# A change to a kernel

A Trainium2 kernel in Tile for eight cores. Each change is traced through the code before it is run; then its result is given, and at the end why.

## The reference

~~~python
import numpy as np
import jax
import jax.numpy as jnp
def _softmax(x, axis=-1):
    return jax.nn.softmax(x, axis=axis)
def _gelu(x):
    return jax.nn.gelu(x, approximate=True)
def _silu(x):
    return jax.nn.silu(x)
def _sigmoid(x):
    return jax.nn.sigmoid(x)
def _layernorm(x, axis=-1, eps=1e-05):
    m = jnp.mean(x, axis=axis, keepdims=True)
    v = jnp.var(x, axis=axis, keepdims=True)
    return (x - m) / jnp.sqrt(v + eps)
def _scatter_add(tgt, idx, src, axis=0):
    return tgt.at[idx].add(src)
def _segment_sum(src, seg, n):
    return jax.ops.segment_sum(src, seg, n)
kernel_name = 'mk_seq_preln_d1_jaxref_r8_780300'
def setup_float32(seed: int=0):
    np.random.seed(seed)
    _w = jnp.asarray
    def _L0_attn_setup():
        import jax, jax.numpy as jnp
        import numpy as np
        NUM_HEADS = 16
        def _l2_normalize_complex(z):
            n = jnp.sqrt(jnp.sum(jnp.abs(z) ** 2, axis=-1, keepdims=True))
            return z / n
        key = jax.random.key(0)
        k1, k2, k3, k4 = jax.random.split(key, 4)
        B, S, D = (4, 512, 256)
        scale = 1.0 / np.sqrt(D)
        return {'x': jax.random.normal(k1, (B, S, D), dtype=jnp.float32), 'W_q': jax.random.normal(k2, (D, D), dtype=jnp.float32) * scale, 'W_kv': jax.random.normal(k3, (D, D), dtype=jnp.float32) * scale, 'W_o': jax.random.normal(k4, (D, D), dtype=jnp.float32) * scale}
    _L0_attn_in = _L0_attn_setup()
    def _L0_ffn_setup():
        import jax, jax.numpy as jnp
        import numpy as np
        B_, S, D = (2, 256, 256)
        F_ = 1024
        R = 16
        H = 16
        HD = D // H
        MOD_SCALE = 0.1
        EPS = 1e-06
        def _rmsnorm(x, w):
            v = jnp.mean(x * x, axis=-1, keepdims=True)
            return x * jax.lax.rsqrt(v + EPS) * w
        def _attention(x, Wq, Wk, Wv, Wo):
            b, s, d = x.shape
            q = (x @ Wq.T).reshape(b, s, H, HD)
            k = (x @ Wk.T).reshape(b, s, H, HD)
            v = (x @ Wv.T).reshape(b, s, H, HD)
            scores = jnp.einsum('bqhd,bkhd->bhqk', q, k) / np.sqrt(HD).astype(np.float32)
            causal = jnp.tril(jnp.ones((s, s), bool))
            scores = jnp.where(causal, scores, jnp.finfo(scores.dtype).min)
            probs = jax.nn.softmax(scores, axis=-1)
            out = jnp.einsum('bhqk,bkhd->bqhd', probs, v).reshape(b, s, d)
            return out @ Wo.T
        key = jax.random.key(0)
        ks = jax.random.split(key, 12)
        sd = 0.02
        return {'hidden_states': jax.random.normal(ks[0], (B_, S, D), jnp.float32), 'ln1_w': jnp.ones((D,), jnp.float32), 'ln2_w': jnp.ones((D,), jnp.float32), 'Wq': jax.random.normal(ks[1], (D, D), jnp.float32) * sd, 'Wk': jax.random.normal(ks[2], (D, D), jnp.float32) * sd, 'Wv': jax.random.normal(ks[3], (D, D), jnp.float32) * sd, 'Wo': jax.random.normal(ks[4], (D, D), jnp.float32) * sd, 'A': jax.random.normal(ks[5], (D, R), jnp.float32) * (0.01 / np.sqrt(D)), 'B': jax.random.normal(ks[6], (R, F_), jnp.float32) * (0.01 / np.sqrt(R)), 'W_in_base': jax.random.normal(ks[7], (F_, D), jnp.float32) * sd, 'W_up_base': jax.random.normal(ks[8], (F_, D), jnp.float32) * sd, 'W_down': jax.random.normal(ks[9], (D, F_), jnp.float32) * sd}
    _L0_ffn_in = _L0_ffn_setup()
    _d = {'L0_attn_x': _L0_attn_in['x'], 'L0_attn_W_q': _L0_attn_in['W_q'], 'L0_attn_W_kv': _L0_attn_in['W_kv'], 'L0_attn_W_o': _L0_attn_in['W_o'], 'L0_ffn_ln1_w': _L0_ffn_in['ln1_w'], 'L0_ffn_ln2_w': _L0_ffn_in['ln2_w'], 'L0_ffn_Wq': _L0_ffn_in['Wq'], 'L0_ffn_Wk': _L0_ffn_in['Wk'], 'L0_ffn_Wv': _L0_ffn_in['Wv'], 'L0_ffn_Wo': _L0_ffn_in['Wo'], 'L0_ffn_A': _L0_ffn_in['A'], 'L0_ffn_B': _L0_ffn_in['B'], 'L0_ffn_W_in_base': _L0_ffn_in['W_in_base'], 'L0_ffn_W_up_base': _L0_ffn_in['W_up_base'], 'L0_ffn_W_down': _L0_ffn_in['W_down']}
    _x0 = _d['L0_attn_x']
    _d['L0_attn_x'] = jax.random.normal(jax.random.fold_in(jax.random.key(0), 1), (1, 1024, 256), dtype=_x0.dtype)
    del _x0
    return _d
def reference_float32(L0_attn_x, L0_attn_W_q, L0_attn_W_kv, L0_attn_W_o, L0_ffn_ln1_w, L0_ffn_ln2_w, L0_ffn_Wq, L0_ffn_Wk, L0_ffn_Wv, L0_ffn_Wo, L0_ffn_A, L0_ffn_B, L0_ffn_W_in_base, L0_ffn_W_up_base, L0_ffn_W_down):
    def _L0_attn_ref(x, W_q, W_kv, W_o):
        import jax, jax.numpy as jnp
        import numpy as np
        NUM_HEADS = 16
        def _l2_normalize_complex(z):
            n = jnp.sqrt(jnp.sum(jnp.abs(z) ** 2, axis=-1, keepdims=True))
            return z / n
        B, S, D = x.shape
        H = NUM_HEADS
        hd = D // H
        q = (x @ W_q.T).reshape(B, S, H, hd)
        kv = (x @ W_kv.T).reshape(B, S, H, hd)
        qf = jnp.fft.fft(q, axis=-1)
        kvf = jnp.fft.fft(kv, axis=-1)
        qf = _l2_normalize_complex(qf)
        kvf = _l2_normalize_complex(kvf)
        kvf = jnp.cumsum(kvf, axis=1)
        qv = qf * kvf
        values_hat = jnp.fft.ifft(qv, axis=-1).real.astype(x.dtype)
        values_hat = values_hat.reshape(B, S, D)
        return values_hat @ W_o.T
    def _L0_ffn_ref(hidden_states, ln1_w, ln2_w, Wq, Wk, Wv, Wo, A, B, W_in_base, W_up_base, W_down):
        import jax, jax.numpy as jnp
        import numpy as np
        B_, S, D = (2, 256, 256)
        F_ = 1024
        R = 16
        H = 16
        HD = D // H
        MOD_SCALE = 0.1
        EPS = 1e-06
        def _rmsnorm(x, w):
            v = jnp.mean(x * x, axis=-1, keepdims=True)
            return x * jax.lax.rsqrt(v + EPS) * w
        def _attention(x, Wq, Wk, Wv, Wo):
            b, s, d = x.shape
            q = (x @ Wq.T).reshape(b, s, H, HD)
            k = (x @ Wk.T).reshape(b, s, H, HD)
            v = (x @ Wv.T).reshape(b, s, H, HD)
            scores = jnp.einsum('bqhd,bkhd->bhqk', q, k) / np.sqrt(HD).astype(np.float32)
            causal = jnp.tril(jnp.ones((s, s), bool))
            scores = jnp.where(causal, scores, jnp.finfo(scores.dtype).min)
            probs = jax.nn.softmax(scores, axis=-1)
            out = jnp.einsum('bhqk,bkhd->bqhd', probs, v).reshape(b, s, d)
            return out @ Wo.T
        residual = hidden_states
        x = _rmsnorm(hidden_states, ln1_w)
        attn = _attention(x, Wq, Wk, Wv, Wo)
        mod = MOD_SCALE * jnp.tanh(attn @ A)
        h = _rmsnorm(residual, ln2_w)
        gate_pre = h @ W_in_base.T + mod * (h @ A) @ B
        gate = jax.nn.silu(gate_pre)
        up = h @ W_up_base.T
        mlp_out = gate * up @ W_down.T
        return residual + mlp_out
    x = L0_attn_x
    x = x + _L0_attn_ref(_layernorm(x, axis=-1), L0_attn_W_q, L0_attn_W_kv, L0_attn_W_o)
    x = x + _L0_ffn_ref(_layernorm(x, axis=-1), L0_ffn_ln1_w, L0_ffn_ln2_w, L0_ffn_Wq, L0_ffn_Wk, L0_ffn_Wv, L0_ffn_Wo, L0_ffn_A, L0_ffn_B, L0_ffn_W_in_base, L0_ffn_W_up_base, L0_ffn_W_down)
    return x
_drawn_inputs = setup_float32
def setup_float32(seed=0):
    import zlib
    import numpy as np
    out = dict(_drawn_inputs(seed))
    spreads = {'L0_ffn_ln1_w': (1.0, 0.6), 'L0_ffn_ln2_w': (1.0, 0.6)}
    factors = {'L0_ffn_Wq': 64.0,
     'L0_ffn_Wk': 64.0,
     'L0_ffn_Wv': 64.0,
     'L0_ffn_Wo': 64.0,
     'L0_ffn_A': 64.0,
     'L0_ffn_B': 64.0,
     'L0_ffn_W_in_base': 3.098,
     'L0_ffn_W_up_base': 3.048,
     'L0_ffn_W_down': 3.063}
    for name, (base, spread) in spreads.items():
        noise = np.random.default_rng([zlib.crc32(name.encode()), seed]).standard_normal(out[name].shape)
        drawn = base * np.exp(spread * noise) if base else spread * noise
        out[name] = jnp.asarray(drawn.astype(out[name].dtype))
    for name, factor in factors.items():
        out[name] = (out[name] * factor).astype(out[name].dtype)
    return out
def setup_inputs():
    return {k: jnp.asarray(v).astype(jnp.bfloat16) for k, v in setup_float32(0).items()}
def reference(**inputs):
    out = reference_float32(**{k: v.astype(jnp.float32) for k, v in inputs.items()})
    return jax.tree.map(lambda v: v.astype(jnp.bfloat16), out)
~~~

## The kernel

This version passes the check below.

~~~python
import numpy as np
import ml_dtypes
from concourse import mybir
import concourse.bass as bass
AF = mybir.ActivationFunctionType
AL = mybir.AluOpType
AX = mybir.AxisListType
BF = mybir.dt.bfloat16
F32 = mybir.dt.float32
EN = mybir.EngineType
NEG = -1.0e30
ONES2 = 1.0019378662109375
ALL8 = ("core_a", "core_b", "hbm")
def input_shard_spec():
    return {"L0_attn_x": (None, ALL8, None)}
def _constants():
    j = np.arange(8)
    d = np.arange(16)
    c = np.cos(2 * np.pi * np.outer(d, j) / 16)
    s = np.sin(2 * np.pi * np.outer(d, j) / 16)
    alt = (-1.0) ** d
    dre, dim = c / 4.0, -s / 4.0
    dim[:, 0] = alt / 4.0
    ga1, ga2, gb = c / 8.0, -c / 8.0, -s / 8.0
    ga1[:, 0] = 1.0 / 16
    ga2[:, 0] = alt / 16
    gb[:, 0] = 0.0
    e8 = np.eye(8)
    dft = np.concatenate([np.kron(e8, dre), np.kron(e8, dim)], 1)
    inv = np.concatenate([np.kron(e8, ga1), np.kron(e8, ga2), np.kron(e8, gb)], 1)
    w = np.array([1.0] + [2.0] * 7)
    ss = np.kron(np.eye(16), np.outer(w, np.ones(8)))
    ident = np.eye(128)
    i = np.arange(128)
    mask = np.where(i[None, :] <= i[:, None], 0.0, NEG)
    def halves(m):
        h = m.reshape(2, 64, 128).transpose(1, 0, 2).reshape(64, 256)
        return np.concatenate([h, h], 0)
    bdm = (i[:, None] // 16 == np.arange(8)[None, :]).astype(float)
    crit = np.concatenate([dft, ident, ss], 1)
    rest = np.concatenate([inv, halves(ident), halves(mask), bdm], 1)
    before = (np.arange(8)[None, :] < np.arange(8)[:, None]).astype(np.float32)
    before = np.ascontiguousarray(np.broadcast_to(before[:, None, :], (8, 128, 8)))
    return crit.astype(ml_dtypes.bfloat16), rest.astype(ml_dtypes.bfloat16), before
def kernel(tc, ins, outs):
    nc = tc.nc
    out = outs[0]
    crit_np, rest_np, before_np = _constants()
    crit_d = nc.inline_tensor(crit_np, name="c_crit")
    rest_d = nc.inline_tensor(rest_np, name="c_rest")
    before_d = nc.inline_tensor(before_np, name="c_before")
    groups = [list(range(8))]
    mm = nc.tensor.matmul
    with tc.sbuf_pool(name="sb", bufs=1) as sb, tc.psum_pool(name="ps", bufs=1) as ps:
        uid = [0]
        def psum(tag, shape, dt=F32):
            uid[0] += 1
            return ps.tile(shape, dt, name=f"{tag}{uid[0]}", tag=tag, bufs={"nat": 2, "st": 3, "o": 1}[tag])
        def act(o, i, func, **kw):
            nc.scalar.activation(out=o, in_=i, func=func, **kw)
        def evac(eng, o, i):
            if eng == "a":
                act(o, i, AF.Copy)
            else:
                nc.vector.tensor_copy(out=o, in_=i)
        def sbt(name, shape, dt=BF):
            return sb.tile(shape, dt, name=name)
        x_sb = sbt("x_sb", [128, 256])
        crit = sbt("crit", [128, 384])
        rest = sbt("rest", [128, 712])
        wq1 = sbt("wq1", [128, 2, 256])
        wkv1 = sbt("wkv1", [128, 2, 256])
        wo1 = sbt("wo1", [128, 2, 256])
        before = sbt("before", [128, 8], F32)
        lnw = sbt("lnw", [128, 4])
        lnf = sbt("lnf", [128, 4], F32)
        wqk = sbt("wqk", [128, 4, 256])
        wv = sbt("wv", [128, 2, 256])
        woa = sbt("woa", [128, 2, 256])
        amat = sbt("amat", [128, 2, 16])
        bmat = sbt("bmat", [16, 1024])
        win = sbt("win", [128, 8, 256])
        wup = sbt("wup", [128, 8, 256])
        wdn = sbt("wdn", [128, 2, 1024])
        tot_all = sbt("tot_all", [128, 8, 2], F32)
        qk = sbt("qk", [128, 2, 8, 128])
        vall = sbt("vall", [128, 8, 34])
        mod_all = sbt("mod_all", [128, 8, 16])
        out_all = sbt("out_all", [128, 8, 256])
        wz = sbt("wz", [128, 128])
        eps = sbt("eps", [128, 2], F32)
        ones = sbt("ones", [128, 128], F32)
        mxt = [sbt(f"mxt{i}", [128, 3, 128]) for i in range(2)]
        dft, ident, ssw = crit[:, 0:128], crit[:, 128:256], crit[:, 256:384]
        inv = rest[:, 0:192]
        idh = rest[:, 192:448].rearrange("p (a b) -> p a b", a=2)
        mkh = rest[:, 448:704].rearrange("p (a b) -> p a b", a=2)
        bdm = rest[:, 704:712]
        order = tc.manual_schedule(engines={EN.PE, EN.Activation, EN.DVE, EN.Pool, EN.SP})
        coll = tc.collective(
            replica_groups=groups,
            shared_outs=[tot_all[:], qk[:], vall[:], mod_all[:], out_all[:]],
            sems=5,
        )
        with order:
            nc.scalar.preload_act_table_set("natural_log_exp_and_others")
            nc.sync.dma_start(out=x_sb[:], in_=ins["L0_attn_x"][0, :, :])
            nc.sync.dma_start(out=crit[:], in_=crit_d[:, :])
            nc.sync.dma_start(out=wkv1[:], in_=ins["L0_attn_W_kv"][:, :].rearrange("(b p) i -> p b i", p=128))
            nc.sync.dma_start(out=wq1[:], in_=ins["L0_attn_W_q"][:, :].rearrange("(b p) i -> p b i", p=128))
            nc.sync.dma_start(out=wo1[:], in_=ins["L0_attn_W_o"][:, :].rearrange("(b p) i -> p b i", p=128))
            nc.sync.dma_start(out=rest[:], in_=rest_d[:, :])
            nc.vector.memset(wz[:].bitcast(F32), 0.0)
            nc.vector.memset(eps[:, 0:1], 1e-5)
            nc.vector.memset(eps[:, 1:2], 1e-11)
            nc.vector.memset(qk[:, 0].rearrange("p a b -> p (a b)").bitcast(F32), 0.0)
            nc.gpsimd.memset(qk[:, 1].rearrange("p a b -> p (a b)").bitcast(F32), ONES2)
            nc.gpsimd.memset(vall[:].rearrange("p a b -> p (a b)").bitcast(F32), ONES2)
            for t in mxt:
                nc.gpsimd.memset(t[:].rearrange("p a b -> p (a b)").bitcast(F32), 0.0)
            nc.vector.memset(ones[:], 1.0)
            for n, key in enumerate(("L0_ffn_Wq", "L0_ffn_Wk")):
                nc.sync.dma_start(out=wqk[:, 2 * n:2 * n + 2, :], in_=ins[key][:, :].rearrange("(b p) i -> p b i", p=128))
            nc.sync.dma_start(out=wv[:], in_=ins["L0_ffn_Wv"][:, :].rearrange("(b p) i -> p b i", p=128))
            nc.sync.dma_start(out=woa[:], in_=ins["L0_ffn_Wo"][:, :].rearrange("(b p) i -> p b i", p=128))
            pid = nc.sync.partition_id()
            nc.sync.dma_start(out=before[:], in_=before_d[bass.ds(pid, 1), :, :].rearrange("a p r -> (a p) r"))
            nc.gpsimd.dma_start(out=amat[:], in_=ins["L0_ffn_A"][:, :].rearrange("(b p) i -> p b i", p=128))
            with nc.allow_non_contiguous_dma(reason="small strided parameter loads"):
                nc.gpsimd.dma_start(out=lnw[:, 0:2], in_=ins["L0_ffn_ln1_w"][:].rearrange("(b p) -> p b", p=128))
                nc.gpsimd.dma_start(out=lnw[:, 2:4], in_=ins["L0_ffn_ln2_w"][:].rearrange("(b p) -> p b", p=128))
            src = ins["L0_ffn_W_in_base"][:, :].rearrange("(b p) i -> p b i", p=128)
            for h in range(4):
                nc.sync.dma_start(out=win[:, 2 * h:2 * h + 2, :], in_=src[:, 2 * h:2 * h + 2, :])
            nc.gpsimd.tensor_copy(out=lnf[:], in_=lnw[:])
            nc.gpsimd.dma_start(out=bmat[:], in_=ins["L0_ffn_B"][:, :])
        with coll as cc, tc.manual_schedule(engines={EN.PE, EN.Activation, EN.DVE, EN.Pool, EN.SP}):
            st6 = sbt("st6", [128, 6], F32)
            mv = sbt("mv", [128, 2], F32)
            rs = sbt("rs", [128, 1], F32)
            xl = sbt("xl", [128, 256])
            nc.vector.bn_stats(out=st6[:], in_=x_sb[:])
            nc.vector.bn_aggr(out=mv[:], in_=st6[:])
            act(rs[:], mv[:, 1:2], AF.Ln, bias=eps[:, 0:1])
            act(rs[:], rs[:], AF.Exp, scale=-0.5)
            nc.vector.tensor_scalar(out=xl[:], in0=x_sb[:], scalar1=mv[:, 0:1], scalar2=rs[:], op0=AL.subtract, op1=AL.mult)
            wf = sbt("wf", [128, 2, 2, 2, 128])
            xt = sbt("xt", [128, 2, 128])
            ob = psum("o", [128, 512])
            def warm(n, dst=None):
                d = psum("st", [128, 128])[:] if dst is None else dst
                for _ in range(n):
                    mm(d, lhsT=wz[:], rhs=wz[:], start=True, stop=True)
            def fold(n, w):
                for ib in range(2):
                    p = psum("st", [128, 2, 128])
                    for o in range(2):
                        mm(p[:, :, 64 * o:64 * o + 64], lhsT=w[:, o, ib * 128:(ib + 1) * 128],
                           rhs=dft.rearrange("p (c f) -> p c f", c=2), start=True, stop=True)
                    evac("ad"[ib], wf[:, n, ib], p[:])
            def spectra(n):
                p = psum("nat", [128, 2, 128])[:]
                for c in range(2):
                    for ib in range(2):
                        mm(p[:, c, :], lhsT=wf[:, n, ib, c, :], rhs=xt[:, ib, :], start=ib == 0, stop=ib == 1)
                sq = sbt(f"sq{n}", [128, 2, 128])
                act(sq[:], p, AF.Square)
                return p, sq
            def norms(n, sq):
                s_p = psum("st", [128, 128])
                for c in range(2):
                    mm(s_p[:], lhsT=ssw, rhs=sq[:, c], start=c == 0, stop=c == 1)
                r = sbt(f"rn{n}", [128, 128], F32)
                act(r[:], s_p[:], AF.Ln)
                act(r[:], r[:], AF.Exp, scale=-0.5)
                return r
            warm(22)
            fold(0, wkv1)
            warm(2)
            xt_p = psum("st", [128, 2, 128], BF)
            for b in range(2):
                nc.tensor.transpose(xt_p[:, b, :], xl[:, b * 128:(b + 1) * 128], ident)
            nc.vector.tensor_copy(out=xt[:], in_=xt_p[:])
            fold(1, wq1)
            spk, sqk = spectra(0)
            wot_p = psum("st", [128, 2, 256], BF)
            for o in range(2):
                for vb in range(2):
                    nc.tensor.transpose(wot_p[:, vb, o * 128:(o + 1) * 128], wo1[:, o, vb * 128:(vb + 1) * 128], ident)
            wot = sbt("wot", [128, 2, 256])
            nc.vector.tensor_copy(out=wot[:], in_=wot_p[:])
            rk = norms(0, sqk)
            spq, sqq = spectra(1)
            wof = sbt("wof", [128, 3, 256])
            def wofold(m):
                p = psum("st", [128, 256])
                for vb in range(2):
                    mm(p[64 * vb:64 * vb + 64, :], lhsT=inv[:, 64 * m:64 * m + 64], rhs=wot[:, vb, :], start=True, stop=True)
                return p
            w0 = wofold(0)
            kn = sbt("kn", [128, 2, 128], F32)
            tot = sbt("tot", [128, 2], F32)
            for c in range(2):
                nc.vector.tensor_tensor_reduce(out=kn[:, c, :], in0=spk[:, c, :], in1=rk[:], scale=1.0, scalar=0.0,
                                               op0=AL.mult, op1=AL.add, accum_out=tot[:, c:c + 1])
            cc.remote_dma_broadcast_einops(tot_all[:], tot[:], remote_sem=cc.sems[0], repeat="R p c -> S p R c")
            cc.wait_inc(cc.sems[0], 16, acquire=[tot_all[:]])
            rq = norms(1, sqq)
            nc.vector.memset(wup[0:1, 0, 0:1], 0.0)
            src = ins["L0_ffn_W_up_base"][:, :].rearrange("(b p) i -> p b i", p=128)
            for h in range(4):
                nc.sync.dma_start(out=wup[:, 2 * h:2 * h + 2, :], in_=src[:, 2 * h:2 * h + 2, :])
            src = ins["L0_ffn_W_down"][:, :].rearrange("(b p) i -> p b i", p=128)
            for b in range(2):
                for h in range(2):
                    nc.sync.dma_start(out=wdn[:, b, 512 * h:512 * h + 512], in_=src[:, b, 512 * h:512 * h + 512])
            act(wof[:, 0], w0[:], AF.Copy)
            w1 = wofold(1)
            act(wof[:, 1], w1[:], AF.Copy)
            w2 = wofold(2)
            act(wof[:, 2], w2[:], AF.Copy)
            x1_p = ob[:, 0:256]
            mm(x1_p, lhsT=ident, rhs=x_sb[:], start=True, stop=False)
            qn = sbt("qn", [128, 2, 128], F32)
            kc = sbt("kc", [128, 2, 128], F32)
            for c in range(2):
                nc.vector.tensor_tensor_scan(out=kc[:, c, :], data0=ones[:], data1=kn[:, c, :], initial=0.0, op0=AL.mult, op1=AL.add)
            nc.vector.tensor_tensor(out=qn[:], in0=spq, in1=rq[:, None, :].to_broadcast([128, 2, 128]), op=AL.mult)
            wqkt = sbt("wqkt", [128, 2, 2, 2, 128])
            for n in range(2):
                tp = psum("st", [128, 2, 256], BF)
                for ib in range(2):
                    for vb in range(2):
                        nc.tensor.transpose(tp[:, ib, vb * 128:(vb + 1) * 128], wqk[:, 2 * n + vb, ib * 128:(ib + 1) * 128], ident)
                for ib in range(2):
                    evac("a", wqkt[:, n, ib].rearrange("p b (s d) -> p b s d", s=8), tp[:, ib].rearrange("p (s b d) -> p b s d", s=8, b=2))
            wint = sbt("wint", [128, 2, 1024])
            wupt = sbt("wupt", [128, 2, 1024])
            wdnt = sbt("wdnt", [128, 8, 256])
            def wtr(dst, src, ib, hf, eng):
                tp = psum("st", [128, 4, 128], BF)
                for f in range(4):
                    nc.tensor.transpose(tp[:, f, :], src[:, 4 * hf + f, ib * 128:(ib + 1) * 128], ident)
                evac(eng, dst[:, ib, 512 * hf:512 * hf + 512].rearrange("p (f c) -> p f c", f=4), tp[:])
            def wtd(q, eng):
                tp = psum("st", [128, 2, 256], BF)
                for f in range(2):
                    for ob in range(2):
                        fb = 2 * q + f
                        nc.tensor.transpose(tp[:, f, ob * 128:(ob + 1) * 128], wdn[:, ob, fb * 128:(fb + 1) * 128], ident)
                evac(eng, wdnt[:, 2 * q:2 * q + 2, :], tp[:])
            wtr(wint, win, 0, 0, "a")
            pm = sbt("pm", [128, 2, 8], F32)
            pref = sbt("pref", [128, 2], F32)
            for c in range(2):
                nc.vector.tensor_tensor_reduce(out=pm[:, c, :], in0=tot_all[:, :, c], in1=before[:], scale=1.0, scalar=0.0,
                                               op0=AL.mult, op1=AL.add, accum_out=pref[:, c:c + 1])
            pr = sbt("pr", [128, 2, 2, 128])
            for c in range(2):
                nc.vector.scalar_tensor_tensor(out=pr[:, c], in0=kc[:, c:c + 1, :].to_broadcast([128, 2, 128]), scalar=pref[:, c:c + 1],
                                               in1=qn[:], op0=AL.add, op1=AL.mult)
            terms = [(0, 0, 0), (0, 1, 2), (1, 0, 2), (1, 1, 1)]
            for n, (kcix, qix, m) in enumerate(terms):
                mm(x1_p, lhsT=pr[:, kcix, qix, :], rhs=wof[:, m, :], start=False, stop=n == 3)
            st6b = sbt("st6b", [128, 6], F32)
            mvb = sbt("mvb", [128, 2], F32)
            rs2 = sbt("rs2", [128, 2], F32)
            nc.vector.bn_stats(out=st6b[:], in_=x1_p)
            nc.vector.bn_aggr(out=mvb[:], in_=st6b[:])
            act(rs2[:, 0:1], mvb[:, 1:2], AF.Ln, scale=1.0 + 1e-6, bias=eps[:, 1:2])
            act(rs2[:, 0:1], rs2[:, 0:1], AF.Exp, scale=-0.5)
            m_p = psum("st", [128, 2, 16])
            for vb in range(2):
                for o in range(2):
                    mm(m_p[:, vb, :], lhsT=woa[:, o, vb * 128:(vb + 1) * 128], rhs=amat[:, o, :], start=o == 0, stop=o == 1)
            m_sb = sbt("m_sb", [128, 2, 16])
            nc.vector.tensor_copy(out=m_sb[:], in_=m_p[:])
            bd = sbt("bd", [128, 2, 8, 16])
            for vb in range(2):
                nc.gpsimd.tensor_tensor(out=bd[:, vb], in0=m_sb[:, vb:vb + 1, :].to_broadcast([128, 8, 16]),
                                        in1=bdm[:, :, None].to_broadcast([128, 8, 16]), op=AL.mult)
            wtr(wint, win, 1, 0, "d")
            wtr(wupt, wup, 1, 1, "a")
            u = sbt("u", [128, 256])
            ut_p = psum("st", [128, 2, 128], BF)
            ut1 = sbt("ut1", [128, 2, 128])
            ut2 = sbt("ut2", [128, 2, 128])
            for b in range(2):
                sl = slice(b * 128, (b + 1) * 128)
                nc.vector.tensor_scalar(out=u[:, sl], in0=x1_p[:, sl], scalar1=mvb[:, 0:1], scalar2=rs2[:, 0:1], op0=AL.subtract, op1=AL.mult)
            for b in range(2):
                nc.tensor.transpose(ut_p[:, b, :], u[:, b * 128:(b + 1) * 128], ident)
            for ib in range(2):
                nc.vector.tensor_scalar(out=ut1[:, ib], in0=ut_p[:, ib], scalar1=lnf[:, ib:ib + 1], scalar2=None, op0=AL.mult)
            wvt_p = psum("st", [128, 2, 256])
            for ib in range(2):
                for vb in range(2):
                    mm(wvt_p[:, ib, vb * 128:(vb + 1) * 128], lhsT=wv[:, vb, ib * 128:(ib + 1) * 128],
                       rhs=bd[:, vb].rearrange("p h c -> p (h c)"), start=True, stop=True)
            wvt = sbt("wvt", [128, 2, 256])
            qk_s = [sbt(f"qk_s{b}", [128, 2, 128]) for b in range(2)]
            for b in range(2):
                p = psum("nat", [128, 2, 128])[:]
                for n in range(2):
                    for ib in range(2):
                        mm(p[:, n, :], lhsT=wqkt[:, n, ib, b, :], rhs=ut1[:, ib, :], start=ib == 0, stop=ib == 1)
                evac("da"[b], qk_s[b][:], p)
            act(wvt[:], wvt_p[:], AF.Copy)
            warm(8)
            v_p = psum("st", [128, 256])
            for ib in range(2):
                mm(v_p[:], lhsT=ut1[:, ib, :], rhs=wvt[:, ib, :], start=ib == 0, stop=ib == 1)
            v_s = sbt("v_s", [128, 256])
            act(v_s[:], v_p[:], AF.Copy)
            for b in range(2):
                cc.remote_dma_broadcast_einops(qk[64 * b:64 * b + 16], qk_s[b][:], remote_sem=cc.sems[1], rearrange="R (S d) g t -> S d g R t")
            cc.remote_dma_broadcast_einops(vall[:, :, 1:33], v_s[:], remote_sem=cc.sems[2], rearrange="R t (S f) -> S t R f")
            cc.wait_inc(cc.sems[1], 32, acquire=[qk[:]])
            cc.wait_inc(cc.sems[2], 16, acquire=[vall[:]])
            for ib in range(2):
                nc.vector.tensor_scalar(out=ut2[:, ib], in0=ut_p[:, ib], scalar1=lnf[:, 2 + ib:3 + ib], scalar2=None, op0=AL.mult)
            act(rs2[:, 1:2], mvb[:, 1:2], AF.Ln, bias=eps[:, 0:1])
            act(rs2[:, 1:2], rs2[:, 1:2], AF.Exp, scale=-0.5)
            r1 = sbt("r1", [128, 2], F32)
            nc.gpsimd.tensor_scalar(out=r1[:, 0:1], in0=rs2[:, 1:2], scalar1=1.0, scalar2=None, op0=AL.add)
            nc.gpsimd.tensor_scalar(out=r1[:, 1:2], in0=mvb[:, 0:1], scalar1=rs2[:, 1:2], scalar2=-1.0, op0=AL.mult, op1=AL.mult)
            res = sbt("res", [128, 256], F32)
            wtr(wint, win, 0, 1, "d")
            warm(6)
            wtr(wint, win, 1, 1, "d")
            warm(6)
            act(res[:], x1_p, AF.Identity, scale=r1[:, 0:1], bias=r1[:, 1:2])
            units = ((3,), (7,), (6,), (5,), (4,), (2,), (0, 1))
            LAST = 2
            N = len(units)
            blocks = [[(j, qt, kt) for j, qt in enumerate(un) for kt in range(qt + 1)] for un in units]
            o_f = ob[:, 0:272].rearrange("p (q c) -> p q c", q=8)
            od = ob[:, 384:512]
            pt = [[sbt(f"pt{i}{h}", [128, 8, 128]) for h in range(2)] for i in range(2)]
            qm = [sbt(f"qm{i}", [128, 3, 128]) for i in range(2)]
            pts, qms = {}, {}
            def rows(h):
                return slice(64 * h, 64 * h + 64)
            def NAT(i, h):
                if i >= N:
                    return []
                p = psum("nat", [128, 1024])
                r = rows(h)
                ops = []
                c = 0
                red = []
                for j, qt in enumerate(units[i]):
                    nk, base = qt + 1, c
                    k = 0
                    while k < nk:
                        n = min(nk - k, 4 - (c // 128) % 4)
                        ops.append(lambda c=c, n=n, k=k, qt=qt, nk=nk: mm(
                            p[:, c:c + 128 * n], lhsT=qk[r, 0, qt, :], rhs=qk[r, 1, k:k + n, :], start=True, stop=k + n != nk))
                        c += 128 * n
                        k += n
                    for z in range(2):
                        ops.append(lambda c=c, z=z: mm(p[:, c - 128:c], lhsT=idh[r, z, :], rhs=mkh[r, z, :], start=False, stop=z == 1))
                    red.append((j, base, c))
                def reduce():
                    for j, c0, c1 in red:
                        nc.vector.tensor_reduce(out=mxt[i % 2][:, j, 32 + 64 * h:33 + 64 * h], in_=p[:, c0:c1], axis=AX.X, op=AL.max, negate=True)
                ops.append(reduce)
                return ops
            def MT(i):
                if i >= N:
                    return
                p = psum("st", [128, 4, 128])
                for j, qt in enumerate(units[i]):
                    mm(p[:, j], lhsT=mxt[i % 2][:, j, :], rhs=ident, start=True, stop=False)
                    mm(p[:, j], lhsT=ident, rhs=qk[:, 0, qt, :], start=False, stop=True)
                n = len(units[i])
                qms[i] = (qm[i % 2][:, 0:n], p[:, 0:n])
            def EV(i):
                if i in qms:
                    act(*qms[i], AF.Copy)
            def ST(i, h, half):
                if not 0 <= i < N:
                    return []
                bl = blocks[i][4 * half:4 * half + 4]
                if not bl:
                    return []
                r = rows(h)
                p = psum("st", [128, 4, 128])
                pts[i, h, half] = (p, len(bl))
                ops = []
                for s, (j, qt, kt) in enumerate(bl):
                    ops.append(lambda s=s, j=j, qt=qt, kt=kt: mm(p[:, s], lhsT=qk[r, 1, kt, :], rhs=qm[i % 2][r, j, :], start=True, stop=kt != qt))
                    if kt == qt:
                        for z in range(2):
                            ops.append(lambda s=s, z=z: mm(p[:, s], lhsT=mkh[r, z, :], rhs=idh[r, z, :], start=False, stop=z == 1))
                return ops
            def EXP(i, h, half):
                if (i, h, half) in pts:
                    p, n = pts[i, h, half]
                    act(pt[i % 2][h][:, 4 * half:4 * half + n, :], p[:, 0:n], AF.Exp, scale=0.25)
            def PV(i, h):
                if not 0 <= i < N:
                    return
                for s, (j, qt, kt) in enumerate(blocks[i]):
                    mm(o_f[:, qt, 17 * h:17 * h + 17], lhsT=pt[i % 2][h][:, s, :], rhs=vall[:, kt, 17 * h:17 * h + 17],
                       start=kt == 0, stop=kt == qt)
            def run(*lists):
                for ops in lists:
                    for op in ops:
                        op()
            ups = sbt("ups", [128, 8, 128])
            base = {}
            def proj(key, w):
                d = psum("nat", [128, 8, 128])
                base[key] = d
                return [lambda fb=fb, ib=ib: mm(d[:, fb, :], lhsT=w[:, ib, fb * 128:(fb + 1) * 128], rhs=ut2[:, ib, :],
                                                start=fb % 4 == 0 and ib == 0, stop=key == "up" and fb % 4 == 3 and ib == 1)
                        for fb in range(8) for ib in range(2)]
            rl = sbt("rl", [128, 8, 2], F32)
            on = sbt("on", [128, 8, 2, 16], F32)
            md = sbt("md", [128, 8, 16])
            def norm(q0, q1):
                nc.vector.reciprocal(out=rl[:, q0:q1], in_=o_f[:, q0:q1, 0:34:33])
                nc.vector.tensor_tensor(out=on[:, q0:q1], in0=o_f[:, q0:q1, 1:33].rearrange("p q (h c) -> p q h c", h=2),
                                        in1=rl[:, q0:q1, :, None].to_broadcast([128, q1 - q0, 2, 16]), op=AL.mult)
                nc.vector.tensor_tensor(out=md[:, q0:q1], in0=on[:, q0:q1, 0], in1=on[:, q0:q1, 1], op=AL.add)
            p0 = psum("nat", [128, 2, 512])
            qt0 = units[0][0]
            for h in range(2):
                mm(p0[:, h, :], lhsT=qk[rows(h), 0, qt0, :], rhs=qk[rows(h), 1, 0:4, :], start=True, stop=False)
            for z in range(2):
                for h in range(2):
                    mm(p0[:, h, 384:512], lhsT=idh[rows(h), z, :], rhs=mkh[rows(h), z, :], start=False, stop=z == 1)
            nc.vector.tensor_reduce(out=mxt[0][:, 0, 32:128:64], in_=p0[:], axis=AX.X, op=AL.max, negate=True)
            run(NAT(1, 0))
            wtr(wupt, wup, 0, 0, "a")
            wtr(wupt, wup, 1, 0, "a")
            MT(0)
            EV(0)
            run(NAT(1, 1))
            wtr(wupt, wup, 0, 1, "a")
            for i in range(N):
                n = NAT(i + 2, 0)
                run(ST(i, 1, 0), n[:1], ST(i, 1, 1), n[1:])
                EXP(i, 1, 0)
                EXP(i, 1, 1)
                PV(i - 1, 0)
                MT(i + 1)
                EV(i + 1)
                n = NAT(i + 2, 1)
                run(n[:1], ST(i, 0, 0), n[1:], ST(i, 0, 1))
                EXP(i, 0, 0)
                EXP(i, 0, 1)
                PV(i, 1)
                if i == N - 1:
                    norm(LAST, 8)
            up = proj("up", wupt)
            run(up)
            PV(N - 1, 0)
            norm(0, LAST)
            gate = proj("gate", wint)
            run(gate[:4])
            nc.scalar.preload_act_table_set("silu_and_others")
            cc.remote_dma_broadcast_einops(mod_all[:], md[:], remote_sem=cc.sems[3], rearrange="R p S c -> S p R c")
            cc.wait_inc(cc.sems[3], 16, acquire=[mod_all[:]])
            up_p, g_p = base["up"], base["gate"]
            nc.vector.tensor_copy(out=ups[:, 0:4], in_=up_p[:, 0:4])
            run(gate[4:])
            wtd(0, "d")
            wtd(1, "a")
            act(ups[:, 4:8], up_p[:, 4:8], AF.Copy)
            wtd(2, "d")
            wtd(3, "a")
            ha_p = psum("st", [16, 128])
            for ib in range(2):
                mm(ha_p[:], lhsT=amat[:, ib, :], rhs=ut2[:, ib, :], start=ib == 0, stop=ib == 1)
            hat = sbt("hat", [16, 128], F32)
            nc.vector.tensor_scalar(out=hat[:], in0=ha_p[:], scalar1=0.1, scalar2=None, op0=AL.mult)
            mod_p = psum("st", [16, 128])
            for r in range(8):
                mm(mod_p[:], lhsT=mod_all[:, r, :], rhs=ident, start=r == 0, stop=r == 7)
            th = sbt("th", [16, 128], F32)
            act(th[:], mod_p[:], AF.Tanh)
            m2 = sbt("m2", [16, 128])
            nc.vector.tensor_tensor(out=m2[:], in0=th[:], in1=hat[:], op=AL.mult)
            gs = sbt("gs", [128, 8, 128])
            gu = sbt("gu", [128, 8, 128])
            y_p = ob[:, 0:256]
            for fb in range(8):
                mm(g_p[:, fb, :], lhsT=bmat[:, fb * 128:(fb + 1) * 128], rhs=m2[:], start=False, stop=fb % 4 == 3)
            for hf in range(2):
                sl = slice(4 * hf, 4 * hf + 4)
                act(gs[:, sl], g_p[:, sl], AF.Silu)
                nc.vector.tensor_tensor(out=gu[:, sl], in0=gs[:, sl], in1=ups[:, sl], op=AL.mult)
                for fb in range(4 * hf, 4 * hf + 4):
                    mm(y_p, lhsT=gu[:, fb, :], rhs=wdnt[:, fb, :], start=fb == 0, stop=fb == 7)
            y = sbt("y", [128, 256])
            nc.vector.tensor_tensor(out=y[:], in0=y_p, in1=res[:], op=AL.add)
            cc.remote_dma_broadcast_einops(out_all[:], y[:], remote_sem=cc.sems[4], repeat="R p f -> S p R f")
            cc.wait_inc(cc.sems[4], 16, acquire=[out_all[:]])
        nc.sync.dma_start(out=out[0, :, :].rearrange("(r p) f -> p r f", r=8, p=128), in_=out_all[:])
~~~

## The check

Each version is built for the chip and then run in the instruction-level simulator with its race detector on. The run must end, and the outputs must be finite and agree with the reference within bounds. A version can fail by a data race, a semaphore race, a deadlock, NaN or inf, wrong values, a read of memory that it has not written, or a refusal by the build. The simulator fills memory that was never written with NaN and refuses most reads of bytes that still belong to an earlier tile. Tile gives a tile its slot at its first write; tiles of one tag take their slots in the order in which the code first writes them, while other ready work may be reordered; a deadlock over slots is found when the kernel is built. The race detector takes semaphore waits and drains, with what follows from them, as order. Queue order serves between TensorE's matmuls and transposes, except in the row-tile case below; on another engine it does not order a compute instruction's write after an earlier compute instruction's read, whatever the distance. It also counts as data races, when nothing orders them, two engines on one PSUM bank and 32-partition quadrant, reads included; two matmuls from different row tiles of one tiling mode into one bank and quadrant; and two Pool instructions in which different Q7 cores both read or both write the same 16 partitions, the cores being counted from each operand's start partition. A wait on an engine's compute instruction covers its earlier compute instructions. Most reads of SBUF or PSUM bytes last written under another tensor's name are refused, padding included.

## Change 1, to the kernel above

~~~diff
--- before.py
+++ after.py
@@ -2,6 +2,7 @@
 import ml_dtypes
 from concourse import mybir
 import concourse.bass as bass
+from concourse.replica_groups import CoreAddress, get_dma_mask_from_physical, logical_to_physical_core_id
 AF = mybir.ActivationFunctionType
 AL = mybir.AluOpType
 AX = mybir.AxisListType
@@ -36,9 +37,13 @@
     def halves(m):
         h = m.reshape(2, 64, 128).transpose(1, 0, 2).reshape(64, 256)
         return np.concatenate([h, h], 0)
+    idh, mkh = halves(ident), halves(mask)
+    for p in (63, 127):
+        idh[p, 128:192], idh[p, 192:256] = 1.0, 0.0
+        mkh[p, 192:256] = NEG
     bdm = (i[:, None] // 16 == np.arange(8)[None, :]).astype(float)
     crit = np.concatenate([dft, ident, ss], 1)
-    rest = np.concatenate([inv, halves(ident), halves(mask), bdm], 1)
+    rest = np.concatenate([inv, idh, mkh, bdm], 1)
     before = (np.arange(8)[None, :] < np.arange(8)[:, None]).astype(np.float32)
     before = np.ascontiguousarray(np.broadcast_to(before[:, None, :], (8, 128, 8)))
     return crit.astype(ml_dtypes.bfloat16), rest.astype(ml_dtypes.bfloat16), before
@@ -90,7 +95,7 @@
         wz = sbt("wz", [128, 128])
         eps = sbt("eps", [128, 2], F32)
         ones = sbt("ones", [128, 128], F32)
-        mxt = [sbt(f"mxt{i}", [128, 3, 128]) for i in range(2)]
+        mxt = [sbt(f"mxt{i}", [128, 3, 128]) for i in range(3)]
         dft, ident, ssw = crit[:, 0:128], crit[:, 128:256], crit[:, 256:384]
         inv = rest[:, 0:192]
         idh = rest[:, 192:448].rearrange("p (a b) -> p a b", a=2)
@@ -250,6 +255,7 @@
                         nc.tensor.transpose(tp[:, f, ob * 128:(ob + 1) * 128], wdn[:, ob, fb * 128:(fb + 1) * 128], ident)
                 evac(eng, wdnt[:, 2 * q:2 * q + 2, :], tp[:])
             wtr(wint, win, 0, 0, "a")
+            wtr(wint, win, 1, 0, "a")
             pm = sbt("pm", [128, 2, 8], F32)
             pref = sbt("pref", [128, 2], F32)
             for c in range(2):
@@ -279,8 +285,8 @@
             for vb in range(2):
                 nc.gpsimd.tensor_tensor(out=bd[:, vb], in0=m_sb[:, vb:vb + 1, :].to_broadcast([128, 8, 16]),
                                         in1=bdm[:, :, None].to_broadcast([128, 8, 16]), op=AL.mult)
-            wtr(wint, win, 1, 0, "d")
-            wtr(wupt, wup, 1, 1, "a")
+            wtr(wint, win, 0, 1, "d")
+            wtr(wint, win, 1, 1, "a")
             u = sbt("u", [128, 256])
             ut_p = psum("st", [128, 2, 128], BF)
             ut1 = sbt("ut1", [128, 2, 128])
@@ -292,6 +298,7 @@
                 nc.tensor.transpose(ut_p[:, b, :], u[:, b * 128:(b + 1) * 128], ident)
             for ib in range(2):
                 nc.vector.tensor_scalar(out=ut1[:, ib], in0=ut_p[:, ib], scalar1=lnf[:, ib:ib + 1], scalar2=None, op0=AL.mult)
+            nc.vector.tensor_scalar(out=ut2[:, 0], in0=ut_p[:, 0], scalar1=lnf[:, 2:3], scalar2=None, op0=AL.mult)
             wvt_p = psum("st", [128, 2, 256])
             for ib in range(2):
                 for vb in range(2):
@@ -306,7 +313,9 @@
                         mm(p[:, n, :], lhsT=wqkt[:, n, ib, b, :], rhs=ut1[:, ib, :], start=ib == 0, stop=ib == 1)
                 evac("da"[b], qk_s[b][:], p)
             act(wvt[:], wvt_p[:], AF.Copy)
-            warm(8)
+            nc.vector.tensor_scalar(out=ut2[:, 1], in0=ut_p[:, 1], scalar1=lnf[:, 3:4], scalar2=None, op0=AL.mult)
+            wtr(wupt, wup, 1, 1, "d")
+            wtr(wupt, wup, 0, 0, "d")
             v_p = psum("st", [128, 256])
             for ib in range(2):
                 mm(v_p[:], lhsT=ut1[:, ib, :], rhs=wvt[:, ib, :], start=ib == 0, stop=ib == 1)
@@ -317,92 +326,96 @@
             cc.remote_dma_broadcast_einops(vall[:, :, 1:33], v_s[:], remote_sem=cc.sems[2], rearrange="R t (S f) -> S t R f")
             cc.wait_inc(cc.sems[1], 32, acquire=[qk[:]])
             cc.wait_inc(cc.sems[2], 16, acquire=[vall[:]])
-            for ib in range(2):
-                nc.vector.tensor_scalar(out=ut2[:, ib], in0=ut_p[:, ib], scalar1=lnf[:, 2 + ib:3 + ib], scalar2=None, op0=AL.mult)
             act(rs2[:, 1:2], mvb[:, 1:2], AF.Ln, bias=eps[:, 0:1])
             act(rs2[:, 1:2], rs2[:, 1:2], AF.Exp, scale=-0.5)
             r1 = sbt("r1", [128, 2], F32)
             nc.gpsimd.tensor_scalar(out=r1[:, 0:1], in0=rs2[:, 1:2], scalar1=1.0, scalar2=None, op0=AL.add)
             nc.gpsimd.tensor_scalar(out=r1[:, 1:2], in0=mvb[:, 0:1], scalar1=rs2[:, 1:2], scalar2=-1.0, op0=AL.mult, op1=AL.mult)
             res = sbt("res", [128, 256], F32)
-            wtr(wint, win, 0, 1, "d")
-            warm(6)
-            wtr(wint, win, 1, 1, "d")
-            warm(6)
+            wtr(wupt, wup, 1, 0, "d")
+            wtr(wupt, wup, 0, 1, "a")
+            wtd(0, "d")
             act(res[:], x1_p, AF.Identity, scale=r1[:, 0:1], bias=r1[:, 1:2])
             units = ((3,), (7,), (6,), (5,), (4,), (2,), (0, 1))
             LAST = 2
-            N = len(units)
             blocks = [[(j, qt, kt) for j, qt in enumerate(un) for kt in range(qt + 1)] for un in units]
             o_f = ob[:, 0:272].rearrange("p (q c) -> p q c", q=8)
-            od = ob[:, 384:512]
-            pt = [[sbt(f"pt{i}{h}", [128, 8, 128]) for h in range(2)] for i in range(2)]
-            qm = [sbt(f"qm{i}", [128, 3, 128]) for i in range(2)]
+            pt = [[sbt(f"pt{i}{h}", [128, 8, 128]) for h in range(2)] for i in range(3)]
+            qm = [sbt(f"qm{i}", [128, 3, 128]) for i in range(3)]
             pts, qms = {}, {}
             def rows(h):
                 return slice(64 * h, 64 * h + 64)
-            def NAT(i, h):
-                if i >= N:
-                    return []
-                p = psum("nat", [128, 1024])
+            def diag(p, r, c, natural):
+                ops = []
+                for z in range(2):
+                    k = slice(64 * z, 64 * z + 64)
+                    w, x = (idh[r, z, :], mkh[r, z, k]) if natural else (mkh[r, z, :], idh[r, z, k])
+                    ops.append(lambda z=z, w=w, x=x: mm(p[:, c + 64 * z:c + 64 * z + 64], lhsT=w, rhs=x, start=False, stop=z == 1))
+                return ops
+            def fill(i, h, p):
                 r = rows(h)
-                ops = []
-                c = 0
-                red = []
+                ops, red, c = [], [], 0
                 for j, qt in enumerate(units[i]):
-                    nk, base = qt + 1, c
-                    k = 0
+                    nk, base, k = qt + 1, c, 0
                     while k < nk:
                         n = min(nk - k, 4 - (c // 128) % 4)
                         ops.append(lambda c=c, n=n, k=k, qt=qt, nk=nk: mm(
                             p[:, c:c + 128 * n], lhsT=qk[r, 0, qt, :], rhs=qk[r, 1, k:k + n, :], start=True, stop=k + n != nk))
                         c += 128 * n
                         k += n
-                    for z in range(2):
-                        ops.append(lambda c=c, z=z: mm(p[:, c - 128:c], lhsT=idh[r, z, :], rhs=mkh[r, z, :], start=False, stop=z == 1))
+                    ops += diag(p, r, c - 128, True)
                     red.append((j, base, c))
+                return ops, red
+            def NAT(i, h):
+                p = psum("nat", [128, 1024])
+                ops, red = fill(i, h, p)
                 def reduce():
                     for j, c0, c1 in red:
-                        nc.vector.tensor_reduce(out=mxt[i % 2][:, j, 32 + 64 * h:33 + 64 * h], in_=p[:, c0:c1], axis=AX.X, op=AL.max, negate=True)
-                ops.append(reduce)
-                return ops
+                        nc.vector.tensor_reduce(out=mxt[i % 3][:, j, 32 + 64 * h:33 + 64 * h], in_=p[:, c0:c1], axis=AX.X, op=AL.max, negate=True)
+                return ops + [reduce]
+            def NAT2(i):
+                p = psum("nat", [128, 2, 512])
+                a, red = fill(i, 0, p[:, 0])
+                b, _ = fill(i, 1, p[:, 1])
+                zipped(a, b)
+                for j, c0, c1 in red:
+                    nc.vector.tensor_reduce(out=mxt[i % 3][:, j, 32:128:64], in_=p[:, :, c0:c1], axis=AX.X, op=AL.max, negate=True)
             def MT(i):
-                if i >= N:
-                    return
                 p = psum("st", [128, 4, 128])
                 for j, qt in enumerate(units[i]):
-                    mm(p[:, j], lhsT=mxt[i % 2][:, j, :], rhs=ident, start=True, stop=False)
+                    mm(p[:, j], lhsT=mxt[i % 3][:, j, :], rhs=ident, start=True, stop=False)
                     mm(p[:, j], lhsT=ident, rhs=qk[:, 0, qt, :], start=False, stop=True)
                 n = len(units[i])
-                qms[i] = (qm[i % 2][:, 0:n], p[:, 0:n])
-            def EV(i):
-                if i in qms:
-                    act(*qms[i], AF.Copy)
-            def ST(i, h, half):
-                if not 0 <= i < N:
-                    return []
+                qms[i] = (qm[i % 3][:, 0:n], p[:, 0:n])
+            def EV(i, eng="a"):
+                evac(eng, *qms[i])
+            def ST(i, h, half=None):
+                if half is None:
+                    return ST(i, h, 0) + ST(i, h, 1)
                 bl = blocks[i][4 * half:4 * half + 4]
                 if not bl:
                     return []
                 r = rows(h)
-                p = psum("st", [128, 4, 128])
-                pts[i, h, half] = (p, len(bl))
+                p = psum("st", [128, 512])
+                pts[i, h, half] = (p[:].rearrange("p (s q) -> p s q", s=4), len(bl))
                 ops = []
                 for s, (j, qt, kt) in enumerate(bl):
-                    ops.append(lambda s=s, j=j, qt=qt, kt=kt: mm(p[:, s], lhsT=qk[r, 1, kt, :], rhs=qm[i % 2][r, j, :], start=True, stop=kt != qt))
+                    ops.append(lambda s=s, j=j, qt=qt, kt=kt: mm(p[:, 128 * s:128 * s + 128], lhsT=qk[r, 1, kt, :], rhs=qm[i % 3][r, j, :], start=True, stop=kt != qt))
                     if kt == qt:
-                        for z in range(2):
-                            ops.append(lambda s=s, z=z: mm(p[:, s], lhsT=mkh[r, z, :], rhs=idh[r, z, :], start=False, stop=z == 1))
+                        ops += diag(p, r, 128 * s, False)
                 return ops
             def EXP(i, h, half):
                 if (i, h, half) in pts:
                     p, n = pts[i, h, half]
-                    act(pt[i % 2][h][:, 4 * half:4 * half + n, :], p[:, 0:n], AF.Exp, scale=0.25)
+                    act(pt[i % 3][h][:, 4 * half:4 * half + n, :], p[:, 0:n], AF.Exp, scale=0.25)
+            def zipped(a, b):
+                for k in range(max(len(a), len(b))):
+                    for ops in (a, b):
+                        if k < len(ops):
+                            ops[k]()
             def PV(i, h):
-                if not 0 <= i < N:
-                    return
                 for s, (j, qt, kt) in enumerate(blocks[i]):
-                    mm(o_f[:, qt, 17 * h:17 * h + 17], lhsT=pt[i % 2][h][:, s, :], rhs=vall[:, kt, 17 * h:17 * h + 17],
+                    mm(o_f[:, qt, 17 * h:17 * h + 17], lhsT=pt[i % 3][h][:, s, :], rhs=vall[:, kt, 17 * h:17 * h + 17],
                        start=kt == 0, stop=kt == qt)
             def run(*lists):
                 for ops in lists:
@@ -424,40 +437,80 @@
                 nc.vector.tensor_tensor(out=on[:, q0:q1], in0=o_f[:, q0:q1, 1:33].rearrange("p q (h c) -> p q h c", h=2),
                                         in1=rl[:, q0:q1, :, None].to_broadcast([128, q1 - q0, 2, 16]), op=AL.mult)
                 nc.vector.tensor_tensor(out=md[:, q0:q1], in0=on[:, q0:q1, 0], in1=on[:, q0:q1, 1], op=AL.add)
-            p0 = psum("nat", [128, 2, 512])
-            qt0 = units[0][0]
-            for h in range(2):
-                mm(p0[:, h, :], lhsT=qk[rows(h), 0, qt0, :], rhs=qk[rows(h), 1, 0:4, :], start=True, stop=False)
-            for z in range(2):
-                for h in range(2):
-                    mm(p0[:, h, 384:512], lhsT=idh[rows(h), z, :], rhs=mkh[rows(h), z, :], start=False, stop=z == 1)
-            nc.vector.tensor_reduce(out=mxt[0][:, 0, 32:128:64], in_=p0[:], axis=AX.X, op=AL.max, negate=True)
+            NAT2(0)
             run(NAT(1, 0))
-            wtr(wupt, wup, 0, 0, "a")
-            wtr(wupt, wup, 1, 0, "a")
             MT(0)
             EV(0)
             run(NAT(1, 1))
-            wtr(wupt, wup, 0, 1, "a")
-            for i in range(N):
-                n = NAT(i + 2, 0)
-                run(ST(i, 1, 0), n[:1], ST(i, 1, 1), n[1:])
-                EXP(i, 1, 0)
-                EXP(i, 1, 1)
-                PV(i - 1, 0)
-                MT(i + 1)
-                EV(i + 1)
-                n = NAT(i + 2, 1)
-                run(n[:1], ST(i, 0, 0), n[1:], ST(i, 0, 1))
-                EXP(i, 0, 0)
-                EXP(i, 0, 1)
-                PV(i, 1)
-                if i == N - 1:
-                    norm(LAST, 8)
+            zipped(NAT(2, 0), ST(0, 1))
+            EXP(0, 1, 0)
+            run(ST(0, 0))
+            EXP(0, 0, 0)
+            MT(1)
+            EV(1)
+            run(NAT(2, 1))
+            PV(0, 1)
+            PV(0, 0)
+            zipped(NAT(3, 0), ST(1, 1))
+            EXP(1, 1, 0)
+            EXP(1, 1, 1)
+            zipped(NAT(3, 1), ST(1, 0))
+            MT(2)
+            EXP(1, 0, 0)
+            EV(2)
+            EXP(1, 0, 1)
+            run(NAT(4, 0))
+            PV(1, 1)
+            zipped(NAT(4, 1), ST(2, 0))
+            MT(3)
+            EXP(2, 0, 0)
+            EV(3)
+            EXP(2, 0, 1)
+            PV(1, 0)
+            NAT2(5)
+            run(ST(2, 1))
+            EXP(2, 1, 0)
+            EXP(2, 1, 1)
+            PV(2, 0)
+            NAT2(6)
+            MT(4)
+            zipped(ST(3, 0, 0), ST(3, 1, 0))
+            EXP(3, 0, 0)
+            EV(4)
+            EXP(3, 1, 0)
+            PV(2, 1)
+            zipped(ST(3, 0, 1), ST(3, 1, 1))
+            EXP(3, 0, 1)
+            EXP(3, 1, 1)
+            MT(5)
+            EV(5, "d")
+            zipped(ST(4, 0, 0), ST(4, 1, 0))
+            EXP(4, 0, 0)
+            EXP(4, 1, 0)
+            PV(3, 0)
+            PV(3, 1)
+            MT(6)
+            EV(6, "d")
+            zipped(ST(4, 0, 1), ST(4, 1, 1))
+            EXP(4, 0, 1)
+            EXP(4, 1, 1)
+            zipped(ST(5, 0), ST(5, 1))
+            EXP(5, 0, 0)
+            EXP(5, 1, 0)
+            PV(4, 0)
+            PV(4, 1)
+            zipped(ST(6, 0), ST(6, 1))
+            EXP(6, 0, 0)
+            EXP(6, 1, 0)
             up = proj("up", wupt)
-            run(up)
-            PV(N - 1, 0)
+            run(up[:8])
+            PV(5, 0)
+            PV(5, 1)
+            norm(LAST, 8)
+            PV(6, 0)
+            PV(6, 1)
             norm(0, LAST)
+            run(up[8:])
             gate = proj("gate", wint)
             run(gate[:4])
             nc.scalar.preload_act_table_set("silu_and_others")
@@ -466,7 +519,6 @@
             up_p, g_p = base["up"], base["gate"]
             nc.vector.tensor_copy(out=ups[:, 0:4], in_=up_p[:, 0:4])
             run(gate[4:])
-            wtd(0, "d")
             wtd(1, "a")
             act(ups[:, 4:8], up_p[:, 4:8], AF.Copy)
             wtd(2, "d")
@@ -496,6 +548,17 @@
                     mm(y_p, lhsT=gu[:, fb, :], rhs=wdnt[:, fb, :], start=fb == 0, stop=fb == 7)
             y = sbt("y", [128, 256])
             nc.vector.tensor_tensor(out=y[:], in0=y_p, in1=res[:], op=AL.add)
-            cc.remote_dma_broadcast_einops(out_all[:], y[:], remote_sem=cc.sems[4], repeat="R p f -> S p R f")
-            cc.wait_inc(cc.sems[4], 16, acquire=[out_all[:]])
-        nc.sync.dma_start(out=out[0, :, :].rearrange("(r p) f -> p r f", r=8, p=128), in_=out_all[:])
+            for arm in tc.SwitchCoreId([EN.Pool, EN.SP]):
+                rank = arm.logical % 8
+                me = logical_to_physical_core_id(arm.logical, arm.node_id_4)
+                root = logical_to_physical_core_id(arm.logical - rank, arm.node_id_4)
+                dst = CoreAddress.from_physical(root)
+                mask = get_dma_mask_from_physical(me, root)
+                cc.remote_dma(out_all[:, rank, :], y[:], remote_sem=cc.sems[4], pid=dst.pnc, routing_id=dst.rid, dma_engine_mask=mask)
+                if rank == 0:
+                    total = 0
+                    for r in range(8):
+                        src = logical_to_physical_core_id(arm.logical + r, arm.node_id_4)
+                        total += bin(get_dma_mask_from_physical(src, root)).count("1")
+                    cc.wait_inc(cc.sems[4], total, acquire=[out_all[:]])
+                    nc.sync.dma_start(out=out[0, :, :].rearrange("(r p) f -> p r f", r=8, p=128), in_=out_all[:])
~~~

### Trace

1. Hunks in order.
- Import of `CoreAddress`, `get_dma_mask_from_physical`, `logical_to_physical_core_id`.
- `_constants`: rows 63 and 127 of `idh` and `mkh` are edited in their z=1 half.
- `mxt` goes from 2 to 3 tiles.
- `wtr` calls move earlier; `ut2` is computed earlier; `warm(8)` and two `warm(6)` go.
- `pt` goes to 3 pairs of tiles and `qm` to 3 tiles.
- `diag`, `fill`, `NAT2` and `zipped` are new, and the loop over units is unrolled by hand.
- `up` is split around `PV(5)`, `norm` and `PV(6)`.
- `wtd(0)` moves earlier.
- The last broadcast becomes a `cc.remote_dma` to a root core, and only rank 0 waits and writes `out`.

2. Mask, natural side. Does one K=64 matmul per 64-column half give the full mask? For z=0 the columns are k=0..63. Rows q<64 get `mask[q,k]`; rows q≥64 get 0, which is right because k<q. For z=1 the columns are k=64..127. Partition p<63 gives row 64+p its mask row. Partition 63 has `idh[p, 128:192] = 1.0`, so all q<64 get `mkh[63, 192:256] = NEG`. Row 127 loses its identity entry, but its mask is all 0. The result is exact. Row 127 of the constants serves h=1 in the same way.

3. Mask, transposed side: `w = mkh[r, z, :]`, `x = idh[r, z, k]`. For z=0, q=0..63 gets `mask[q, 0:128]`, NEG at k≥64 included; this half is unedited. For z=1 only `idh` columns 64..127 are used, and row 63 is zero there, so q=127 receives 0 and the NEG entries of partition 63 are multiplied by 0. NEG is finite in bf16, so no NaN arises. Correct.

4. Accumulation bits. Each diag follows its own `start=True` matmul in the same bank. Can another start in that bank come between? The Trainium skill's PSUM page says `first_mm` clears the bits of the whole 2 KiB bank. In `ST` the order is start s, then diag s, then start s+1. `zipped` alternates two lists, but these write different tiles: nat against st, two st tiles, or `p[:, 0]` and `p[:, 1]` of a 4 KiB tile, which are two banks. For unit 6, `fill` writes columns 0:128 and its diag, then 128:384 and the diag at 256. Nothing accumulates on a cleared column.

5. Row tiles. h=0 uses partitions 0..63 and h=1 uses 64..127, so a shared bank would be a race. `NAT2` gives them banks 0 and 1; `zipped(ST(3,0,0), ST(3,1,0))` gives them two st slots. When a slot changes from one row tile to another, the new first write waits for the EXP or reduce that released the old tile, which itself waited for those matmuls. No pair remains.

6. st slots (3). Count the live tiles in written order.
- First trips: MT(0)/EV(0), one live; ST(0,1)/EXP; ST(0,0)/EXP; MT(1)/EV(1).
- ST(1,1) takes two, and both EXPs follow. ST(1,0) takes two and MT(2) a third before `EXP(1, 0, 0)`: three live, and the slots being reused were read by EV(1) and EXP(1,1,*) written earlier.
- ST(2,0) takes two and MT(3) a third; EXP, EV(3), EXP release them.
- Middle: MT(4) and ST(3,0,0), ST(3,1,0): three, all released before the next zip.
- Last: ST(4,*,1) two, ST(5,*) two, ST(6,*) two, each followed by its EXPs.
The count never reaches four. Earlier, `ut_p` stays until `ut2[:, 1]`, beside `wvt_p` only; the two `wtr` calls come after that read, each evacuated at once.

7. nat slots (2). The order is NAT2(0), NAT(1,0), NAT(1,1), NAT(2,0), NAT(2,1), NAT(3,0), NAT(3,1), NAT(4,0), NAT(4,1), NAT2(5), NAT2(6), up, gate. Each reduce is the last op of its list, or follows at once, so a tile is released before the second next is written. Banks: 2·2 + 3 + 1 = 8, unchanged.

8. The triple buffers. `mxt[0]` is rewritten by NAT(3,0) after MT(0) and by NAT2(6) after MT(3). `mxt[1]` by NAT(4,0) after MT(1); `mxt[2]` by NAT2(5) after MT(2). All three are zeroed by the Pool memset loop, so column 1 of `mxt[0]`, first used by unit 6, is defined. `qm[0]` is rewritten by EV(3) after ST(0) and by EV(6) after ST(3); EV(4) follows ST(1), EV(5) follows ST(2). `pt[0]`: EXP(3) follows PV(0), EXP(6) follows PV(3). `pt[1]`: EXP(4) follows PV(1). `pt[2]`: EXP(5) follows PV(2). Every PV follows both of its EXP halves in the text: PV(1,0) comes after `EXP(1, 0, 1)`, PV(4,*) after `EXP(4, 1, 1)`. Tile draws the waits from these accesses.

9. The `ob` bank. `norm(LAST, 8)` reads q=2..7; units 0..5 cover 3,7,6,5,4,2, and PV(5) precedes it. PV(6) then writes q=0,1 in that same bank while VectorE may be reading. Is this a collision? Both are accesses to one tile, and Tile serializes same-bank accesses of two engines within a tensor. `up[:8]` fills fb 0..3, its first bank, and `up[8:]` starts the second with fb=4, so the split falls on a start flag.

10. Moved transposes. `wint` gets (0,0), (1,0), (0,1), (1,1); `wupt` gets (1,1), (0,0), (1,0), (0,1); `wdnt` gets q=0..3. `wupt` is written before `up`, `wint` before `gate` and `wdnt` before the down projection. `ut2` is written from `ut_p` with `lnf[:, 2:3]` and `lnf[:, 3:4]`, the same scalars as before. New operands are VectorE reads of PSUM with SBUF outputs, which are legal. The SBUF growth is two `pt` tiles, one `qm` and one `mxt`: 4096 + 768 + 768 bytes per partition, small.

11. The gather. Each core sends `y` to `out_all[:, rank, :]` on the root; the eight slices are disjoint and fill [128, 8, 256]. The root waits for `total`, the sum of the set bits of the masks from every source to the root. Does that match the increments? In the passing code eight sources give 16, two per source, which agrees with one increment per engine used; the sum uses the same function and arguments as each sender's mask. The wait is for the whole sum, so no subset meets it, and `sems[4]` has no other user. `acquire=[out_all[:]]` precedes the output DMA. Non-root cores do not read `out_all`.

12. Non-root cores no longer write `out`. Is that read by the check? Every core wrote a full copy before, so each core has its own. Whether the check reads all copies or the root's alone is not in the printed lines; nor is the body of `SwitchCoreId` or `remote_dma`. This doubt stays open and lowers the chance without naming a fault.

13. Weighing. The mask rewrite, slots, row tiles and triple buffers all close. The riskiest new access is the remote write into the root's `out_all`, closed by `cc.wait_inc(cc.sems[4], total, acquire=[out_all[:]])`. If something does fail, unwritten output copies on ranks 1..7 or the arm's wait are the likeliest places. The forecast is a pass.

Verdict before the run: it passes the check (chance of passing: 73 in 100).

### Result

The version passed the check.

## Why change 1 passed

A near version produced NaN or inf:

~~~text
concourse.bass_interp.WorkerFailure: Worker process crashed during simulation: 1 (exit code 1), 2 (exit code 1), 3 (exit code 1), 4 (exit code 1), 5 (exit code 1), 6 (exit code 1), 7 (exit code 1), 8 (exit code 1)
Worker 1 raised bass_rust.NonfiniteError: dt.float32@st65_687_set:[[512, 128], [1, 512]]_acted has 1311 nonfinite elements, 2.00042724609375%
(The other workers' errors are in this exception's `raised`, and on stderr.)
~~~

From that version to this one (the hunks that bear on the fault; 3 others are left out):

~~~diff
--- before.py
+++ after.py
@@ -96,5 +96,5 @@
         eps = sbt("eps", [128, 2], F32)
         ones = sbt("ones", [128, 128], F32)
-        mxt = [sbt(f"mxt{i}", [128, 3, 128]) for i in range(2)]
+        mxt = [sbt(f"mxt{i}", [128, 3, 128]) for i in range(3)]
         dft, ident, ssw = crit[:, 0:128], crit[:, 128:256], crit[:, 256:384]
         inv = rest[:, 0:192]
@@ -372,5 +372,5 @@
                 def reduce():
                     for j, c0, c1 in red:
-                        nc.vector.tensor_reduce(out=mxt[i % 2][:, j, 32 + 64 * h:33 + 64 * h], in_=p[:, c0:c1], axis=AX.X, op=AL.max, negate=True)
+                        nc.vector.tensor_reduce(out=mxt[i % 3][:, j, 32 + 64 * h:33 + 64 * h], in_=p[:, c0:c1], axis=AX.X, op=AL.max, negate=True)
                 return ops + [reduce]
             def NAT2(i):
@@ -380,12 +380,12 @@
                 zipped(a, b)
                 for j, c0, c1 in red:
-                    nc.vector.tensor_reduce(out=mxt[i % 2][:, j, 32:128:64], in_=p[:, :, c0:c1], axis=AX.X, op=AL.max, negate=True)
+                    nc.vector.tensor_reduce(out=mxt[i % 3][:, j, 32:128:64], in_=p[:, :, c0:c1], axis=AX.X, op=AL.max, negate=True)
             def MT(i):
                 p = psum("st", [128, 4, 128])
                 for j, qt in enumerate(units[i]):
-                    mm(p[:, j], lhsT=mxt[i % 2][:, j, :], rhs=ident, start=True, stop=False)
+                    mm(p[:, j], lhsT=mxt[i % 3][:, j, :], rhs=ident, start=True, stop=False)
                     mm(p[:, j], lhsT=ident, rhs=qk[:, 0, qt, :], start=False, stop=True)
                 n = len(units[i])
-                qms[i] = (qm[i % 2][:, 0:n], p[:, 0:n])
+                qms[i] = (qm[i % 3][:, 0:n], p[:, 0:n])
             def EV(i, eng="a"):
                 evac(eng, *qms[i])
@@ -401,5 +401,5 @@
                 ops = []
                 for s, (j, qt, kt) in enumerate(bl):
-                    ops.append(lambda s=s, j=j, qt=qt, kt=kt: mm(p[:, 128 * s:128 * s + 128], lhsT=qk[r, 1, kt, :], rhs=qm[i % 2][r, j, :], start=True, stop=kt != qt))
+                    ops.append(lambda s=s, j=j, qt=qt, kt=kt: mm(p[:, 128 * s:128 * s + 128], lhsT=qk[r, 1, kt, :], rhs=qm[i % 3][r, j, :], start=True, stop=kt != qt))
                     if kt == qt:
                         ops += diag(p, r, 128 * s, False)
~~~

The pass rests most on `mxt[i % 3]`, because the hand-written order puts `NAT2(6)` directly before `MT(4)`. With three buffers `NAT2(6)` writes `mxt[0]`, last read by `MT(3)` earlier, while `MT(4)` reads `mxt[1]`, last filled by `NAT(4, 1)`.

In the near version 6 % 2 and 4 % 2 are both 0. `NAT2(6)` put unit 6's negated maximum, that of q tile 0, into the `j = 0` slot of `mxt[0]` before `MT(4)` read it for q tile 4. Unit 4 then exponentiated scores less another tile's maximum, and the exponential overflowed.

The message fits exactly. Counting the `psum` calls in written order, `NAT2(6)` takes 58, `MT(4)` 59, and the 65th is `ST(4, 0, 0)`, the tile `EXP(4, 0, 0)` reads. It holds four blocks, 128 × 512 = 65536 elements, of which 1311 is 2.0004%.

That exponential precedes `EV(6, "d")`, so `qm` is not its cause. A second overwrite hides behind it, not run alone: `EV(6, "d")` would rewrite `qm[0]` before `ST(4, 0, 1)` and `ST(4, 1, 1)`; `% 3` keeps `qm[1]` for them.

The rule comes from the code: Tile orders the accesses as written, and cannot restore a value overwritten before its written read.

On a chip. No chip run of this version is shown, and a pass in the simulator leaves that open.

The trace in hindsight. The forecast was right. Step 8 decided it: it lists the rewrites of `mxt` and `qm` modulo three against their last readers, including NAT2(6) after `MT(3)` and EV(6) after ST(3), and each holds on recount. It did not name the tight pair `NAT2(6)`, `MT(4)`. Step 13 put the main risk in the remote write, whereas the near version broke at the buffer rotation.



Step 11 inferred one increment per engine from 16 and eight sources, and step 12 rested on left-out lines. The pass settles, for this check, that `total` is met and that `out` written by the root alone suffices.

To carry over. When a regular loop is unrolled into a hand order that runs some producers further ahead, list each rotating buffer's writes and last reads by index modulo its count; here `NAT2(6)` before `MT(4)` needed three `mxt` buffers.
